# A change to a kernel

A Trainium2 kernel in Tile for eight cores. Each change is traced through the code before it is run; then its result is given, and at the end why.

## The inputs

From the reference program:

~~~python
kernel_name = 'mk_seq_postln_d1_jaxref_r8_83b021'
~~~

The reference program's inputs, by name, type and shape, before any split over the cores:

~~~text
L0_attn_embeddings: bfloat16 [8, 512, 128]
L0_attn_W_Q: bfloat16 [128, 128]
L0_attn_W_K: bfloat16 [128, 128]
L0_attn_W_V: bfloat16 [128, 128]
L0_ffn_gate_w: bfloat16 [128, 8]
L0_ffn_gate_b: bfloat16 [8]
L0_ffn_w1: bfloat16 [8, 128, 512]
L0_ffn_b1: bfloat16 [8, 512]
L0_ffn_w2: bfloat16 [8, 512, 128]
L0_ffn_b2: bfloat16 [8, 128]
L0_ffn_ln_g: bfloat16 [128]
L0_ffn_ln_b: bfloat16 [128]
~~~

## The kernel

This version passes the check below.

~~~python
import concourse.bass as bass
import concourse.tile as tile
from concourse import mybir
from concourse.libnrt import (
    PhysicalAddress,
    get_dma_mask_from_physical,
    logical_to_physical_core_id,
)
F32 = mybir.dt.float32
BF16 = mybir.dt.bfloat16
ALU = mybir.AluOpType
ACT = mybir.ActivationFunctionType
AX = mybir.AxisListType
ET = mybir.EngineType
NEG = -1.0e30
EPS = 1e-5
TEMP = 0.9
def input_shard_spec():
    return {"L0_attn_embeddings": (("core_a", "core_b", "hbm"), None, None)}
def _bcast(ap, parts):
    a = ap.unsqueeze(0)
    return a.broadcast_to([parts, *a.shape[1:]])
def kernel(tc, ins, outs):
    nc = tc.nc
    V, S, T, G = nc.vector, nc.scalar, nc.tensor, nc.gpsimd
    emb = ins["L0_attn_embeddings"]
    out = outs[0]
    scale = 1.0 / float(128.0) ** 0.5
    with (
        tc.sbuf_pool(name="const", bufs=1) as cp,
        tc.sbuf_pool(name="work", bufs=4) as wk,
        tc.sbuf_pool(name="hid", bufs=3) as hp,
        tc.psum_pool(name="ps", bufs=1) as ps,
    ):
        uid = [0]
        def bank(n):
            uid[0] += 1
            return ps.tile([128, 512], F32, name=f"b{uid[0]}", offset=2048 * n)
        def bankh(n):
            uid[0] += 1
            return ps.tile([128, 1024], BF16, name=f"b{uid[0]}", offset=2048 * n)
        def big(n):
            uid[0] += 1
            return ps.tile([128, 2, 512], F32, name=f"b{uid[0]}", offset=4096 * n)
        x_sb = cp.tile([128, 4, 128], BF16, name="x_sb")
        wq = cp.tile([128, 128], BF16, name="wq")
        wk_ = cp.tile([128, 128], BF16, name="wk")
        wva = cp.tile([128, 144], BF16, name="wva")
        gw = cp.tile([128, 8], BF16, name="gw")
        gb = cp.tile([1, 8], BF16, name="gb")
        w1 = cp.tile([128, 8, 512], BF16, name="w1")
        w1p = cp.tile([128, 8, 512], BF16, name="w1p")
        w2 = cp.tile([128, 8, 4, 128], BF16, name="w2")
        b2 = cp.tile([16, 2, 128], BF16, name="b2")
        lng = cp.tile([128, 128], BF16, name="lng")
        lnb = cp.tile([128, 128], BF16, name="lnb")
        w1d = ins["L0_ffn_w1"]
        w2d = ins["L0_ffn_w2"]
        def load_w1(es):
            nc.sync.dma_start(out=w1[:, es], in_=w1d[es].rearrange("e d f -> d e f"))
        def load_w2(es):
            nc.sync.dma_start(out=w2[:, es], in_=w2d[es].rearrange("e (p q) d -> p e q d", q=4))
        V.memset(b2[:], 0.0)
        nc.sync.dma_start(out=x_sb[:], in_=emb[0].rearrange("(c p) d -> p c d", p=128))
        nc.sync.dma_start(out=wq[:], in_=ins["L0_attn_W_Q"][:, :])
        nc.sync.dma_start(out=wk_[:], in_=ins["L0_attn_W_K"][:, :])
        nc.sync.dma_start(out=wva[:, 0:128], in_=ins["L0_attn_W_V"][:, :])
        nc.sync.dma_start(out=gw[:], in_=ins["L0_ffn_gate_w"][:, :])
        load_w1(slice(0, 2))
        nc.sync.dma_start(out=gb[:], in_=ins["L0_ffn_gate_b"][:].unsqueeze(0))
        row = cp.tile([128, 4, 512], BF16, name="row")
        for es in (slice(2, 4), slice(4, 6)):
            nc.sync.dma_start(out=row[:, es.start - 2:es.stop - 2], in_=_bcast(w1d[es, 127, :], 128))
            load_w1(es)
        load_w1(slice(6, 8))
        nc.sync.dma_start(out=w1p[127:128].rearrange("o e f -> o (e f)"),
                          in_=ins["L0_ffn_b1"][:, :].rearrange("e f -> (e f)").unsqueeze(0))
        load_w2(slice(0, 2))
        load_w2(slice(2, 4))
        load_w2(slice(4, 8))
        for k in range(2):
            nc.sync.dma_start(out=b2[8 * k:8 * k + 8, k], in_=ins["L0_ffn_b2"][:, :])
        nc.sync.dma_start(out=lnb[:], in_=_bcast(ins["L0_ffn_ln_b"][:], 128))
        nc.sync.dma_start(out=lng[:], in_=_bcast(ins["L0_ffn_ln_g"][:], 128))
        gath = [cp.tile([128, 7, 128], BF16, name=f"gath{c}") for c in range(4)]
        groups = [list(range(8))]
        with (
            tc.collective(replica_groups=groups, shared_outs=[g[:] for g in gath], sems=4) as cc,
            tc.manual_schedule(engines={ET.PE, ET.Activation, ET.DVE, ET.Pool}),
        ):
            recv = cc.sems
            negones = cp.tile([128, 128], BF16, name="negones")
            V.memset(negones[:], -1.0)
            ident = cp.tile([128, 128], BF16, name="ident")
            V.memset(ident[:], 0.0)
            dummy = cp.tile([128, 1], F32, name="dummy")
            V.memset(dummy[:], 0.0)
            S.activation(dummy[:], dummy[:], ACT.Exp)
            G.affine_select(out=ident[:], in_=ident[:], compare_op=ALU.not_equal, fill=1.0,
                            base=0, pattern=[[-1, 128]], channel_multiplier=1)
            wide = negones[:].unsqueeze(1).broadcast_to([128, 2, 128])
            wt = bank(7)
            def warm(k):
                for _ in range(k):
                    T.matmul(wt[:, 0:256].rearrange("p (a b) -> p a b", b=128), negones[:], wide)
            warm(10)
            maskq = cp.tile([128, 128], BF16, name="maskq")
            V.memset(maskq[:], 0.0)
            G.affine_select(out=maskq[:], in_=maskq[:], compare_op=ALU.is_ge, fill=NEG,
                            base=0, pattern=[[-1, 128]], channel_multiplier=1)
            maskk = cp.tile([128, 128], BF16, name="maskk")
            V.memset(maskk[:], 0.0)
            G.affine_select(out=maskk[:], in_=maskk[:], compare_op=ALU.is_ge, fill=NEG,
                            base=0, pattern=[[1, 128]], channel_multiplier=-1)
            a0 = cp.tile([128, 128], BF16, name="a0")
            G.affine_select(out=a0[:], in_=ident[:], compare_op=ALU.not_equal, fill=-1.0,
                            base=-127, pattern=[[0, 128]], channel_multiplier=1)
            ones = cp.tile([128, 128], BF16, name="ones")
            V.memset(ones[:], 1.0)
            mhalf = cp.tile([128, 1], F32, name="mhalf")
            V.memset(mhalf[:], -0.5)
            va = cp.tile([128, 4, 137], BF16, name="va")
            V.memset(va[:, :, 136:137], 1.0)
            x1b = cp.tile([128, 4, 128], BF16, name="x1b")
            V.memset(x1b[:, :, 127:128], 1.0)
            tieb = cp.tile([128, 8], F32, name="tieb")
            for e in range(8):
                V.memset(tieb[:, e:e + 1], -1e-6 * e)
            xt = cp.tile([128, 512], BF16, name="xt")
            qt = cp.tile([128, 512], BF16, name="qt")
            kt = cp.tile([128, 512], BF16, name="kt")
            for a in range(2):
                xt_ps = bankh(a)
                hs = slice(a * 256, a * 256 + 256)
                for b in range(2):
                    T.transpose(xt_ps[:, b * 128:(b + 1) * 128], x_sb[:, 2 * a + b, :], ident[:])
                (V.tensor_copy if a == 0 else S.copy)(xt[:, hs], xt_ps[:, 0:256])
            warm(2)
            for a in range(2):
                hs = slice(a * 256, a * 256 + 256)
                q_ps = bank(2 + 2 * a)
                T.matmul(q_ps[:, 0:256], wq[:], xt[:, hs])
                S.copy(qt[:, hs], q_ps[:, 0:256])
                k_ps = bank(3 + 2 * a)
                T.matmul(k_ps[:, 0:256], wk_[:], xt[:, hs])
                V.tensor_copy(kt[:, hs], k_ps[:, 0:256])
            xe = cp.tile([128, 4, 136], F32, name="xe")
            G.tensor_copy(xe[:, :, 0:128], x_sb[:])
            sp = [None] * 4
            m = [wk.tile([128, 1], F32, name="m") for _ in range(4)]
            dg = [wk.tile([128, 128], BF16, name="dg") for _ in range(4)]
            pt = [wk.tile([128, 512], BF16, name="pt") for _ in range(4)]
            def qi(i):
                return qt[:, i * 128:(i + 1) * 128]
            def s_mm(i):
                n = (i + 1) * 128
                T.matmul(sp[i][0], qi(i), kt[:, 0:n], start=True, stop=False)
                T.matmul(sp[i][0][:, n - 128:n], ident[:], maskq[:], start=False, stop=True)
            def s_max(i):
                V.reduce_max(m[i][:], sp[i][0], axis=AX.X)
                V.tensor_scalar(dg[i][:], ident[:], m[i][:], None, ALU.mult)
            def st_mm(i):
                st = sp[i][1]
                for j in range(i + 1):
                    sj = st[:, j * 128:(j + 1) * 128]
                    T.matmul(sj, kt[:, j * 128:(j + 1) * 128], qi(i), start=True, stop=False)
                    if j == i:
                        T.matmul(sj, ident[:], maskk[:], start=False, stop=False)
                    T.matmul(sj, negones[:], dg[i][:], start=False, stop=True)
            def exps(i):
                S.activation(pt[i][:, 0:(i + 1) * 128], sp[i][1], ACT.Exp, scale=scale)
            def prep(e, wp):
                T.matmul(wp, a0[:], w1[:, e, :])
            def prep_out(e, wp):
                S.copy(w1p[0:127, e, :], wp[0:127])
            w1q = w1p[:].rearrange("d e (p q) -> d e q p", q=4)
            def s_bank(n, i):
                return bank(n)[:, 0:(i + 1) * 128]
            def prep1(e, n):
                wp = bank(n)
                prep(e, wp[:])
                prep_out(e, wp[:])
            wvt_ps = bankh(6)
            T.transpose(wvt_ps[:, 0:128], wva[:, 0:128], ident[:])
            wvt = cp.tile([128, 128], BF16, name="wvt")
            S.copy(wvt[:], wvt_ps[:, 0:128])
            G.tensor_copy(wva[:, 136:144], gw[:])
            sp[0] = (s_bank(0, 0), s_bank(4, 0))
            sp[1] = (s_bank(1, 1), s_bank(5, 1))
            s_mm(0)
            s_max(0)
            s_mm(1)
            s_max(1)
            sm_ps = bank(6)
            T.matmul(sm_ps[:, 0:8], wvt[:], gw[:])
            T.matmul(sm_ps[:, 8:16], ones[:], gw[:])
            T.matmul(sm_ps[:, 16:24], ones[0:1, :], gb[:])
            S.copy(wva[:, 128:136], sm_ps[:, 0:8])
            csgb = cp.tile([128, 16], F32, name="csgb")
            S.copy(csgb[:], sm_ps[:, 8:24])
            G.tensor_tensor(csgb[:, 8:16], csgb[:, 8:16], tieb[:], ALU.add)
            def sub(e):
                G.tensor_tensor(w1p[0:127, e, :], w1[0:127, e, :], row[0:127, e - 2, :], ALU.subtract)
            for e in range(2, 5):
                sub(e)
            prep1(0, 3)
            sp[2] = (s_bank(2, 2), s_bank(0, 2))
            s_mm(2)
            s_max(2)
            st_mm(0)
            exps(0)
            sp[3] = (s_bank(3, 3), s_bank(1, 3))
            s_mm(3)
            def vproj(a):
                v_ps = bank(6 + a)
                for b in range(2):
                    c = 2 * a + b
                    T.matmul(v_ps[:, b * 144:b * 144 + 144], xt[:, c * 128:(c + 1) * 128], wva[:])
                v3 = v_ps[:, 0:288].rearrange("p (b n) -> p b n", b=2)
                S.copy(va[:, 2 * a:2 * a + 2, 0:136], v3[:, :, 0:136])
                S.copy(xe[:, 2 * a:2 * a + 2, 128:136], v3[:, :, 136:144])
            vproj(0)
            st_mm(1)
            exps(1)
            y = cp.tile([128, 4, 136], F32, name="y")
            mv = cp.tile([128, 4, 2], F32, name="mv")
            rstd = cp.tile([128, 4], F32, name="rstd")
            x1T = cp.tile([128, 4, 128], BF16, name="x1T")
            logit = cp.tile([128, 4, 8], F32, name="logit")
            m8 = cp.tile([128, 4, 8], F32, name="m8")
            p = cp.tile([128, 4, 8], F32, name="p")
            acc = cp.tile([128, 4, 128], F32, name="acc")
            xb = cp.tile([128, 4, 128], F32, name="xb")
            op = [None] * 4
            def pv(i, n):
                op[i] = bank(n)
                for j in range(i + 1):
                    T.matmul(op[i][:, 0:137], pt[i][:, j * 128:(j + 1) * 128], va[:, j, :],
                             start=(j == 0), stop=(j == i))
            def ln1(i):
                V.scalar_tensor_tensor(y[:, i, :], xe[:, i, :], op[i][:, 136:137], op[i][:, 0:136],
                                       ALU.mult, ALU.add)
                er2 = wk.tile([128, 1], F32, name="er2")
                V.tensor_scalar(er2[:], op[i][:, 136:137], EPS, op[i][:, 136:137], ALU.mult, ALU.mult)
                yield
                bs = wk.tile([128, 6], F32, name="bs")
                V.bn_stats(bs[:], y[:, i, 0:128])
                yield
                V.bn_aggr(mv[:, i, :], bs[:])
                yield
                ve = wk.tile([128, 1], F32, name="ve")
                V.tensor_scalar(ve[:], mv[:, i, 1:2], er2[:], None, ALU.add)
                G.tensor_tensor(rstd[:, i:i + 1], ve[:], mhalf[:], ALU.pow)
                yield
                V.tensor_scalar(x1b[:, i, 0:127], y[:, i, 0:127], mv[:, i, 0:1], rstd[:, i:i + 1],
                                ALU.subtract, ALU.mult)
                yield
            def x1t_mm(i, n, copy):
                tp = bankh(n)
                T.transpose(tp[:, 0:128], x1b[:, i, :], ident[:])
                copy(x1T[:, i, :], tp[:, 0:128])
            def gate(a, n0, n1):
                t2 = slice(2 * a, 2 * a + 2)
                sh = [128, 2, 8]
                cs = csgb[:, 0:8].unsqueeze(1).broadcast_to(sh)
                gbb = csgb[:, 8:16].unsqueeze(1).broadcast_to(sh)
                lg = logit[:, t2, :]
                V.tensor_tensor(lg, cs, mv[:, t2, 0:1].broadcast_to(sh), ALU.mult)
                yield
                V.tensor_tensor(lg, y[:, t2, 128:136], lg, ALU.subtract)
                yield
                V.tensor_tensor(lg, lg, rstd[:, t2].unsqueeze(2).broadcast_to(sh), ALU.mult)
                yield
                V.tensor_tensor(lg, lg, gbb, ALU.add)
                yield
                for i in (2 * a, 2 * a + 1):
                    V.max(m8[:, i, :], logit[:, i, :])
                yield
                nb = wk.tile([128, 2], F32, name="nb")
                V.tensor_tensor(nb[:], m8[:, t2, 0], m8[:, t2, 1], ALU.add)
                kp = wk.tile(sh, F32, name="kp")
                V.tensor_tensor(kp[:], lg, m8[:, t2, 1:2].broadcast_to(sh), ALU.is_ge)
                yield
                z = wk.tile(sh, F32, name="z")
                V.scalar_tensor_tensor(z[:], lg, 2.0, nb[:].unsqueeze(2).broadcast_to(sh), ALU.mult, ALU.subtract)
                th = wk.tile(sh, F32, name="th")
                S.activation(th[:], z[:], ACT.Tanh, scale=0.5 / TEMP)
                yield
                V.tensor_scalar(th[:], th[:], 0.5, 0.5, ALU.mult, ALU.add)
                yield
                V.tensor_tensor(p[:, t2, :], kp[:], th[:], ALU.mult)
                pb = wk.tile([128, 16], BF16, name="pb")
                V.tensor_tensor(pb[:].rearrange("p (a e) -> p a e", a=2), kp[:], th[:], ALU.mult)
                yield
                tp = bankh(n0)
                T.transpose(tp[0:16, 0:128], pb[:], ident[:])
                pT = wk.tile([16, 128], BF16, name="pT")
                V.tensor_copy(pT[:], tp[0:16, 0:128])
                yield
                bp = bank(n1)
                T.matmul(bp[:, 0:256], pT[:], b2[:].rearrange("k a d -> k (a d)"))
                V.tensor_copy(acc[:, t2, :], bp[:, 0:256].rearrange("p (a d) -> p a d", a=2))
                yield
            def resid(i):
                G.tensor_scalar(xb[:, i, :], y[:, i, 0:128], mv[:, i, 0:1], rstd[:, i:i + 1], ALU.subtract, ALU.mult)
                G.tensor_tensor(xb[:, i, :], xb[:, i, :], lnb[:], ALU.add)
            w1q = w1p[:].rearrange("d e (p q) -> d e q p", q=4)
            hps, hsb = {}, {}
            def ffn1(i, a, n):
                h_ps = big(n)
                for b in range(2):
                    for f in range(4):
                        T.matmul(h_ps[:, b, f * 128:(f + 1) * 128], w1q[:, 2 * a + b, f, :], x1T[:, i, :])
                h = hp.tile([128, 2, 512], BF16, name="h")
                S.activation(h[:], h_ps[:], ACT.Gelu)
                hsb[i, a] = h
            yb = {}
            def ffn2(i, a, n):
                h = hsb[i, a]
                y_ps = bank(n)
                for b in range(2):
                    e = 2 * a + b
                    for f in range(4):
                        T.matmul(y_ps[:, b * 128:(b + 1) * 128], h[:, b, f * 128:(f + 1) * 128], w2[:, e, f, :],
                                 start=(f == 0), stop=(f == 3))
                yb[i, a] = y_ps
            def combine(i, a):
                for b in range(2):
                    e = 2 * a + b
                    V.scalar_tensor_tensor(acc[:, i, :], yb[i, a][:, b * 128:(b + 1) * 128], p[:, i, e:e + 1],
                                           acc[:, i, :], ALU.mult, ALU.add)
            def stats(src):
                bs = wk.tile([128, 6], F32, name="bs")
                V.bn_stats(bs[:], src)
                yield
                mv2 = wk.tile([128, 2], F32, name="mv2")
                V.bn_aggr(mv2[:], bs[:])
                yield
                ve = wk.tile([128, 1], F32, name="ve")
                V.tensor_scalar(ve[:], mv2[:, 1:2], EPS, None, ALU.add)
                rs2 = wk.tile([128, 1], F32, name="rs2")
                G.tensor_tensor(rs2[:], ve[:], mhalf[:], ALU.pow)
                return mv2, rs2
            def finish(i):
                t = wk.tile([128, 128], F32, name="t")
                mv2, rs2 = yield from stats(acc[:, i, :])
                V.scalar_tensor_tensor(t[:], acc[:, i, :], mv2[:, 0:1], lng[:], ALU.subtract, ALU.mult)
                yield
                V.scalar_tensor_tensor(t[:], t[:], rs2[:], xb[:, i, :], ALU.mult, ALU.add)
                yield
                mv3, rs3 = yield from stats(t[:])
                yield
                res = wk.tile([128, 128], BF16, name="res")
                V.tensor_scalar(res[:], t[:], mv3[:, 0:1], rs3[:], ALU.subtract, ALU.mult)
                ts = slice(i * 128, (i + 1) * 128)
                for arm in tc.SwitchCoreId([ET.Pool, ET.SP], n=256):
                    rank = arm.logical % 8
                    base = arm.logical - rank
                    if rank:
                        dst = logical_to_physical_core_id(base, arm.node_id_4)
                        pa = PhysicalAddress.from_phys(dst, node_id=arm.node_id_4)
                        cc.remote_dma(
                            gath[i][:, rank - 1], res[:], remote_sem=recv[i], pid=pa.pnc, routing_id=pa.rid,
                            dma_engine_mask=get_dma_mask_from_physical(arm.pa.phys, dst),
                        )
                    else:
                        cc.wait_entry_barrier(synchronizes=[gath[i][:]])
                        nc.sync.dma_start(out=out[0, ts], in_=res[:])
                        inc = sum(
                            get_dma_mask_from_physical(
                                logical_to_physical_core_id(base + k, arm.node_id_4), arm.pa.phys
                            ).bit_count()
                            for k in range(1, 8)
                        )
                        cc.wait_inc(recv[i], inc, acquire=[gath[i][:]])
                        nc.sync.dma_start(out=out[1:8, ts].rearrange("r p d -> p r d"), in_=gath[i][:])
                yield
            def run(*gens):
                live = list(gens)
                while live:
                    for g in list(live):
                        if next(g, g) is g:
                            live.remove(g)
            def some(queue, k):
                while queue and k:
                    if next(queue[0], queue) is queue:
                        queue.pop(0)
                    else:
                        k -= 1
            L = [ln1(i) for i in range(4)]
            def go(g, k=1):
                for _ in range(k):
                    next(g, None)
            def prepa(e, n):
                wp = bank(n)
                prep(e, wp[:])
                return wp[:]
            vproj(1)
            prep1(1, 4)
            pv(0, 6)
            st_mm(2)
            exps(2)
            s_max(3)
            pv(1, 7)
            st_mm(3)
            exps(3)
            S.activation(dummy[:], dummy[:], ACT.Gelu)
            go(L[0], 2)
            go(L[1])
            go(L[0], 2)
            go(L[1], 3)
            go(L[0])
            x1t_mm(0, 2, V.tensor_copy)
            pv(2, 4)
            pv(3, 5)
            go(L[1])
            sub(5)
            w6 = prepa(6, 6)
            w7 = prepa(7, 7)
            prep_out(6, w6)
            x1t_mm(1, 3, V.tensor_copy)
            ffn1(0, 0, 0)
            prep_out(7, w7)
            ffn1(1, 0, 1)
            g0, g1 = gate(0, 4, 5), gate(1, 6, 7)
            go(L[2])
            go(g0)
            go(L[2])
            go(g0)
            go(L[3])
            go(g0)
            go(L[2])
            go(g0)
            go(L[2])
            go(g0)
            go(L[3])
            go(g0)
            go(L[3])
            go(g0)
            go(L[3])
            ffn1(0, 1, 0)
            ffn2(0, 0, 6)
            go(g0, 4)
            combine(0, 0)
            ffn1(1, 1, 1)
            ffn2(1, 0, 7)
            go(L[2])
            combine(1, 0)
            go(L[3])
            x1t_mm(2, 6, V.tensor_copy)
            ffn1(0, 2, 2)
            ffn2(0, 1, 6)
            go(g1, 2)
            combine(0, 1)
            go(g1, 2)
            x1t_mm(3, 7, V.tensor_copy)
            ffn1(1, 2, 0)
            ffn2(1, 1, 7)
            go(g1, 2)
            combine(1, 1)
            go(g1, 2)
            ffn1(0, 3, 1)
            ffn2(0, 2, 6)
            go(g1)
            combine(0, 2)
            ffn1(1, 3, 2)
            ffn2(1, 2, 7)
            combine(1, 2)
            go(g1)
            ffn1(2, 0, 0)
            ffn2(0, 3, 6)
            combine(0, 3)
            go(g1)
            for i in range(4):
                resid(i)
            queue = [finish(0)]
            some(queue, 2)
            ffn1(2, 1, 1)
            ffn2(1, 3, 7)
            combine(1, 3)
            queue.append(finish(1))
            some(queue, 4)
            steps = [(i, a) for i in range(4) for a in range(4)]
            for n in range(8, 16):
                if n < 14:
                    ffn1(*steps[n + 2], (n + 0) % 3)
                ffn2(*steps[n], 6 + n % 2)
                combine(*steps[n])
                some(queue, 4)
                if steps[n][1] == 3:
                    queue.append(finish(steps[n][0]))
            some(queue, 99)
~~~

## The check

Each version is built for the chip and then run in the instruction-level simulator with its race detector on. The run must end, and the outputs must be finite and agree with the reference within bounds. A version can fail by a data race, a semaphore race, a deadlock, NaN or inf, wrong values, a read of memory that it has not written, or a refusal by the build. The simulator fills memory that was never written with NaN and refuses most reads of bytes that still belong to an earlier tile. Tile gives a tile its slot at its first write; tiles of one tag take their slots in the order in which the code first writes them, while other ready work may be reordered; a deadlock over slots is found when the kernel is built.

## Change 1, to the kernel above

~~~diff
--- before.py
+++ after.py
@@ -66,12 +66,13 @@
         nc.sync.dma_start(out=wk_[:], in_=ins["L0_attn_W_K"][:, :])
         nc.sync.dma_start(out=wva[:, 0:128], in_=ins["L0_attn_W_V"][:, :])
         nc.sync.dma_start(out=gw[:], in_=ins["L0_ffn_gate_w"][:, :])
-        load_w1(slice(0, 2))
-        nc.sync.dma_start(out=gb[:], in_=ins["L0_ffn_gate_b"][:].unsqueeze(0))
-        row = cp.tile([128, 4, 512], BF16, name="row")
-        for es in (slice(2, 4), slice(4, 6)):
-            nc.sync.dma_start(out=row[:, es.start - 2:es.stop - 2], in_=_bcast(w1d[es, 127, :], 128))
+        load_w1(slice(0, 1))
+        row = cp.tile([128, 5, 512], BF16, name="row")
+        for es in (slice(1, 3), slice(3, 6)):
+            nc.sync.dma_start(out=row[:, es.start - 1:es.stop - 1], in_=_bcast(w1d[es, 127, :], 128))
             load_w1(es)
+            if es.start == 1:
+                nc.sync.dma_start(out=gb[:], in_=ins["L0_ffn_gate_b"][:].unsqueeze(0))
         load_w1(slice(6, 8))
         nc.sync.dma_start(out=w1p[127:128].rearrange("o e f -> o (e f)"),
                           in_=ins["L0_ffn_b1"][:, :].rearrange("e f -> (e f)").unsqueeze(0))
@@ -200,17 +201,15 @@
             S.copy(csgb[:], sm_ps[:, 8:24])
             G.tensor_tensor(csgb[:, 8:16], csgb[:, 8:16], tieb[:], ALU.add)
             def sub(e):
-                G.tensor_tensor(w1p[0:127, e, :], w1[0:127, e, :], row[0:127, e - 2, :], ALU.subtract)
-            for e in range(2, 5):
+                G.tensor_tensor(w1p[0:127, e, :], w1[0:127, e, :], row[0:127, e - 1, :], ALU.subtract)
+            for e in range(1, 4):
                 sub(e)
-            prep1(0, 3)
+            prep1(0, 7)
             sp[2] = (s_bank(2, 2), s_bank(0, 2))
             s_mm(2)
             s_max(2)
             st_mm(0)
             exps(0)
-            sp[3] = (s_bank(3, 3), s_bank(1, 3))
-            s_mm(3)
             def vproj(a):
                 v_ps = bank(6 + a)
                 for b in range(2):
@@ -222,6 +221,8 @@
             vproj(0)
             st_mm(1)
             exps(1)
+            sp[3] = (s_bank(3, 3), s_bank(1, 3))
+            s_mm(3)
             y = cp.tile([128, 4, 136], F32, name="y")
             mv = cp.tile([128, 4, 2], F32, name="mv")
             rstd = cp.tile([128, 4], F32, name="rstd")
@@ -299,7 +300,11 @@
                 yield
                 bp = bank(n1)
                 T.matmul(bp[:, 0:256], pT[:], b2[:].rearrange("k a d -> k (a d)"))
-                V.tensor_copy(acc[:, t2, :], bp[:, 0:256].rearrange("p (a d) -> p a d", a=2))
+                bpv = bp[:, 0:256].rearrange("p (a d) -> p a d", a=2)
+                if a == 0:
+                    V.tensor_tensor(acc[:, t2, :], bpv, acc[:, t2, :], ALU.add)
+                else:
+                    V.tensor_copy(acc[:, t2, :], bpv)
                 yield
             def resid(i):
                 G.tensor_scalar(xb[:, i, :], y[:, i, 0:128], mv[:, i, 0:1], rstd[:, i:i + 1], ALU.subtract, ALU.mult)
@@ -315,41 +320,66 @@
                 S.activation(h[:], h_ps[:], ACT.Gelu)
                 hsb[i, a] = h
             yb = {}
-            def ffn2(i, a, n):
+            def ffn2(i, a, n, n2=None):
                 h = hsb[i, a]
                 y_ps = bank(n)
+                yb[i, a] = ys = [y_ps[:, 0:128], y_ps[:, 128:256] if n2 is None else bank(n2)[:, 0:128]]
                 for b in range(2):
                     e = 2 * a + b
                     for f in range(4):
-                        T.matmul(y_ps[:, b * 128:(b + 1) * 128], h[:, b, f * 128:(f + 1) * 128], w2[:, e, f, :],
+                        T.matmul(ys[b], h[:, b, f * 128:(f + 1) * 128], w2[:, e, f, :],
                                  start=(f == 0), stop=(f == 3))
-                yb[i, a] = y_ps
-            def combine(i, a):
+            def combine(i, a, g=None):
                 for b in range(2):
                     e = 2 * a + b
-                    V.scalar_tensor_tensor(acc[:, i, :], yb[i, a][:, b * 128:(b + 1) * 128], p[:, i, e:e + 1],
-                                           acc[:, i, :], ALU.mult, ALU.add)
-            def stats(src):
+                    if e == 0 and i < 2:
+                        V.tensor_scalar(acc[:, i, :], yb[i, a][b], p[:, i, e:e + 1], None, ALU.mult)
+                    else:
+                        V.scalar_tensor_tensor(acc[:, i, :], yb[i, a][b], p[:, i, e:e + 1],
+                                               acc[:, i, :], ALU.mult, ALU.add)
+                    if b == 0 and g is not None:
+                        go(g)
+            epst = cp.tile([128, 1], F32, name="epst")
+            V.memset(epst[:], EPS)
+            def moments(src):
                 bs = wk.tile([128, 6], F32, name="bs")
                 V.bn_stats(bs[:], src)
                 yield
                 mv2 = wk.tile([128, 2], F32, name="mv2")
                 V.bn_aggr(mv2[:], bs[:])
                 yield
+                return mv2
+            def rsqrt(mv2):
                 ve = wk.tile([128, 1], F32, name="ve")
                 V.tensor_scalar(ve[:], mv2[:, 1:2], EPS, None, ALU.add)
                 rs2 = wk.tile([128, 1], F32, name="rs2")
                 G.tensor_tensor(rs2[:], ve[:], mhalf[:], ALU.pow)
-                return mv2, rs2
+                return rs2
             def finish(i):
                 t = wk.tile([128, 128], F32, name="t")
-                mv2, rs2 = yield from stats(acc[:, i, :])
-                V.scalar_tensor_tensor(t[:], acc[:, i, :], mv2[:, 0:1], lng[:], ALU.subtract, ALU.mult)
-                yield
-                V.scalar_tensor_tensor(t[:], t[:], rs2[:], xb[:, i, :], ALU.mult, ALU.add)
-                yield
-                mv3, rs3 = yield from stats(t[:])
-                yield
+                u = wk.tile([128, 128], F32, name="u")
+                mv2 = yield from moments(acc[:, i, :])
+                if i < 3:
+                    rs2 = rsqrt(mv2)
+                    V.scalar_tensor_tensor(u[:], acc[:, i, :], mv2[:, 0:1], lng[:], ALU.subtract, ALU.mult)
+                    yield
+                    V.scalar_tensor_tensor(t[:], u[:], rs2[:], xb[:, i, :], ALU.mult, ALU.add)
+                    yield
+                    mv3 = yield from moments(t[:])
+                    rs3 = rsqrt(mv3)
+                    yield
+                else:
+                    sg = wk.tile([128, 1], F32, name="sg")
+                    S.activation(sg[:], mv2[:, 1:2], ACT.Sqrt, bias=epst[:])
+                    V.scalar_tensor_tensor(u[:], acc[:, i, :], mv2[:, 0:1], lng[:], ALU.subtract, ALU.mult)
+                    e2 = wk.tile([128, 1], F32, name="e2")
+                    V.tensor_scalar(e2[:], mv2[:, 1:2], EPS, EPS, ALU.add, ALU.mult)
+                    V.scalar_tensor_tensor(t[:], xb[:, i, :], sg[:], u[:], ALU.mult, ALU.add)
+                    mv3 = yield from moments(t[:])
+                    sg3 = wk.tile([128, 1], F32, name="sg3")
+                    S.activation(sg3[:], mv3[:, 1:2], ACT.Sqrt, bias=e2[:])
+                    rs3 = wk.tile([128, 1], F32, name="rs3")
+                    V.reciprocal(rs3[:], sg3[:])
                 res = wk.tile([128, 128], BF16, name="res")
                 V.tensor_scalar(res[:], t[:], mv3[:, 0:1], rs3[:], ALU.subtract, ALU.mult)
                 ts = slice(i * 128, (i + 1) * 128)
@@ -396,7 +426,6 @@
                 prep(e, wp[:])
                 return wp[:]
             vproj(1)
-            prep1(1, 4)
             pv(0, 6)
             st_mm(2)
             exps(2)
@@ -405,88 +434,117 @@
             st_mm(3)
             exps(3)
             S.activation(dummy[:], dummy[:], ACT.Gelu)
-            go(L[0], 2)
+            go(L[0], 3)
             go(L[1])
-            go(L[0], 2)
+            go(L[0])
             go(L[1], 3)
             go(L[0])
-            x1t_mm(0, 2, V.tensor_copy)
             pv(2, 4)
             pv(3, 5)
-            go(L[1])
-            sub(5)
             w6 = prepa(6, 6)
             w7 = prepa(7, 7)
             prep_out(6, w6)
+            prep_out(7, w7)
+            x1t_mm(0, 2, V.tensor_copy)
+            ffn1(0, 0, 0)
+            go(L[1])
+            sub(4)
+            sub(5)
             x1t_mm(1, 3, V.tensor_copy)
-            ffn1(0, 0, 0)
-            prep_out(7, w7)
             ffn1(1, 0, 1)
-            g0, g1 = gate(0, 4, 5), gate(1, 6, 7)
+            g0, g1 = gate(0, 4, 5), gate(1, 7, 7)
+            go(g0)
             go(L[2])
             go(g0)
+            go(g0)
             go(L[2])
             go(g0)
+            go(L[2])
+            go(g0)
             go(L[3])
             go(g0)
             go(L[2])
-            go(g0)
-            go(L[2])
-            go(g0)
-            go(L[3])
-            go(g0)
-            go(L[3])
             go(g0)
             go(L[3])
             ffn1(0, 1, 0)
             ffn2(0, 0, 6)
-            go(g0, 4)
+            go(L[3])
+            go(g0, 2)
             combine(0, 0)
+            go(L[3])
+            go(g0)
             ffn1(1, 1, 1)
             ffn2(1, 0, 7)
+            combine(1, 0)
             go(L[2])
-            combine(1, 0)
+            go(g0)
             go(L[3])
             x1t_mm(2, 6, V.tensor_copy)
             ffn1(0, 2, 2)
             ffn2(0, 1, 6)
             go(g1, 2)
             combine(0, 1)
-            go(g1, 2)
             x1t_mm(3, 7, V.tensor_copy)
             ffn1(1, 2, 0)
             ffn2(1, 1, 7)
-            go(g1, 2)
+            go(g1, 3)
             combine(1, 1)
-            go(g1, 2)
             ffn1(0, 3, 1)
             ffn2(0, 2, 6)
-            go(g1)
+            go(g1, 2)
             combine(0, 2)
             ffn1(1, 3, 2)
             ffn2(1, 2, 7)
+            go(g1)
             combine(1, 2)
-            go(g1)
+            for i in range(4):
+                resid(i)
             ffn1(2, 0, 0)
             ffn2(0, 3, 6)
+            go(g1, 2)
             combine(0, 3)
-            go(g1)
-            for i in range(4):
-                resid(i)
-            queue = [finish(0)]
-            some(queue, 2)
+            F = [finish(i) for i in range(4)]
             ffn1(2, 1, 1)
             ffn2(1, 3, 7)
-            combine(1, 3)
-            queue.append(finish(1))
-            some(queue, 4)
-            steps = [(i, a) for i in range(4) for a in range(4)]
-            for n in range(8, 16):
-                if n < 14:
-                    ffn1(*steps[n + 2], (n + 0) % 3)
-                ffn2(*steps[n], 6 + n % 2)
-                combine(*steps[n])
-                some(queue, 4)
-                if steps[n][1] == 3:
-                    queue.append(finish(steps[n][0]))
-            some(queue, 99)
+            go(F[0])
+            combine(1, 3, F[0])
+            go(g1)
+            ffn1(2, 2, 2)
+            ffn2(2, 0, 6)
+            go(F[1])
+            go(F[0])
+            combine(2, 0, F[1])
+            ffn1(2, 3, 0)
+            ffn2(2, 1, 7)
+            go(F[0])
+            go(F[1])
+            combine(2, 1, F[0])
+            ffn1(3, 0, 1)
+            ffn2(2, 2, 6)
+            go(F[0])
+            go(F[1])
+            combine(2, 2, F[0])
+            ffn1(3, 1, 2)
+            ffn2(2, 3, 7)
+            go(F[0])
+            go(F[1])
+            combine(2, 3, F[1])
+            ffn1(3, 2, 0)
+            ffn2(3, 0, 6)
+            go(F[2])
+            combine(3, 0, F[2])
+            go(F[1])
+            ffn1(3, 3, 1)
+            ffn2(3, 1, 7)
+            go(F[1])
+            go(F[2])
+            combine(3, 1)
+            ffn2(3, 2, 6)
+            go(F[2])
+            combine(3, 2, F[2])
+            ffn2(3, 3, 7, 5)
+            go(F[2])
+            S.activation(dummy[:], dummy[:], ACT.Sqrt)
+            combine(3, 3, F[2])
+            go(F[2], 9)
+            go(F[3], 20)
~~~

### Trace

1. Hunks in order.
 - Loads: `w1` now comes as experts 0, 1–2, 3–5, 6–7. `row` grows from 4 to 5 experts with index `es.start - 1`, and `gb` is loaded after the first row group.
 - `sub` indexes `row[e - 1]` and runs for 1..3. `prep1(0, 7)` moves to bank 7, and `s_mm(3)` moves after `exps(1)`.
 - `gate`: for a = 0 the bias product is added to `acc`.
 - `ffn2` takes an optional second bank. `combine` initialises `acc` for i < 2 and may step a generator. `epst` is new.
 - `stats` is split into `moments` and `rsqrt`. `finish` gains tag `u`, and for i = 3 tags `sg`, `e2`, `sg3`, `rs3`.
 - `prep1(1, 4)` goes. The tail order is rewritten, with g1 on bank 7 twice and F[0..3].

2. Row and w1p coverage. Slice 1:3 fills `row[0:2]` and 3:6 fills `row[2:5]`; `sub` reads `row[e - 1]`, so e = 1 reads 0 and e = 5 reads 4. Writers of `w1p[0:127]` are `prep1(0)`, `sub(1..3)`, `sub(4)`, `sub(5)` and `prep_out` for 6 and 7. All eight experts are written, each before its `ffn1`: `ffn1(0, 0, 0)` needs 0 and 1, `ffn1(0, 1, 0)` needs 2 and 3, and `ffn1(0, 2, 2)` needs 4 and 5. Row 127 still comes from the `L0_ffn_b1` load. Expert 1 changes from the `a0` matmul to a subtraction of row 127, which is the same arithmetic: `a0` is the identity with partition 127 set to -1.

3. Early PSUM banks. Is bank 7 free for `prep1(0, 7)`? `wt` is last touched in `warm(2)`, earlier on the same queue. `vproj(1)` is the next user of bank 7, after `prep_out(0)` has read it. `s_mm(3)` writes bank 3, whose `k_ps` was copied into `kt`; `s_max(3)` still follows it. `sp[3][1]` in bank 1 is first written in `st_mm(3)`, after `s_max(1)`.

4. Middle banks. `pv(0, 6)` and `pv(1, 7)` are read only in step 1 of L[0] and L[1], before `prepa(6, 6)` and `prepa(7, 7)`. `pv(2, 4)` and `pv(3, 5)` follow `exps(0)` and `exps(1)`. `x1t_mm(0, 2)` follows `s_max(2)`, and `ffn1(0, 0, 0)` over banks 0–1 follows `exps(2)` and `exps(3)`. `x1t_mm(1, 3)` is copied before `ffn1(1, 0, 1)` takes banks 2–3.

5. Generator counts. L[0] takes 3, 1, 1, and L[1] takes 1, 3, 1. Each therefore reaches its fifth step, the `x1b` write, before its transpose. g0 takes steps 1, 2, 3, 4, 5, 6, 7 before `ffn1(0, 1, 0)`, then 8 and 9, then 10, then 11. L[2] does 1 to 4, then 5 after `combine(1, 0)`; L[3] reaches 4 after `combine(0, 0)` and 5 just before `x1t_mm(2, 6)`. The g0 transpose takes bank 4 and its matmul bank 5, whose `op[2]` and `op[3]` were read in the first steps of L[2] and L[3].

6. Does the gate add to `acc` before `acc` holds anything? g0's step 9 writes `p[:, t2, :]`, then `combine(0, 0)` runs `V.tensor_scalar(acc[:, i, :], yb[i, a][b], p[:, i, e:e + 1], None, ALU.mult)` for e = 0. `combine(1, 0)` does the same for token block 1. Only then does g0's step 11 run `V.tensor_tensor(acc[:, t2, :], bpv, acc[:, t2, :], ALU.add)`. Both halves are written. One input is PSUM and the other SBUF, so the limit of one PSUM tensor input per VectorE instruction in the Trainium skill (PSUM) is kept.

7. g1. Calls 2, 3, 2, 1 bring it to 8; 2 more do 9 and 10 after `ffn2(0, 3, 6)`; the last does 11. Step 10 transposes into bank 7 after `combine(1, 2)` read it, and `pT` copies it out before `ffn2(1, 3, 7)` writes. Step 11 takes bank 7 again after `combine(1, 3, F[0])`. It copies into `acc[:, 2:4]` before `combine(2, 0)`, whose `p` came from step 9. Its inputs from L[2] and L[3], `y`, `mv` and `rstd`, were complete before the first g1 call.

8. FFN buffers. The `ffn1` sequence uses big slots 0, 1, 0, 1, 2, 0, 1, 2, 0, 1, 2, 0, 1, 2, 0, 1. Each reuse follows the Gelu that drained the slot, and slot 2 first comes after g0 left banks 4 and 5. Tag `h` has 3 slots: `ffn1` number k is followed by `ffn2` number k-2, so number k needs only number k-3 to be done. At the last trips `ffn1(3, 3, 1)` precedes `ffn2(3, 1, 7)`, and `ffn2(3, 0, 6)` is already issued. `ffn2(3, 3, 7, 5)` uses bank 7 after `combine(3, 1)` and bank 5 after the Gelu of `ffn1(3, 1, 2)`. Elsewhere two complete groups share a bank sequentially, so the second `start` clears bits of a finished sum, not data.

9. `finish` steps for i < 3: 1 bn_stats, 2 bn_aggr, 3 `rs2` and `u`, 4 `t`, 5 bn_stats, 6 bn_aggr, 7 `rs3`, 8 send. F[0] gets 1 and 2 around `combine(1, 3)`, 3 before `combine(2, 0)`, 4 and 5 around `combine(2, 1)`, 6 and 7 around `combine(2, 2)`, and 8 next. F[1] starts after `combine(1, 3)`, and its 8 comes before `combine(3, 1)`. F[2] starts after `combine(2, 3)`, and `go(F[2], 9)` supplies 8. F[3] runs after `combine(3, 3)`. Thus every `acc[:, i, :]` is final when read, and `resid` wrote `xb` earlier.

10. Can the four slots of tag `mv2` lock? Writes run F0, F1, F0, F1, F2, F2, F3, F3. The fifth needs the first, last read in F[0] step 3; the sixth needs the second, read in F[1] step 3. The seventh and eighth need those last read by F[0] and F[1] step 8. All lie earlier in program order. Tag `rs2` has six writes; the fifth follows F[0] step 4 and the sixth F[1] step 4. `t`, `u` and `res` are four each. No cycle.

11. Arithmetic of i = 3. With sg = sqrt(var + EPS), `t` holds sg times the former sum, so its variance scales by sg squared. `e2` = (var + EPS)·EPS is sg²·EPS, and the reciprocal of sqrt(var3 + e2) gives the same normalised value. `epst` is set by `V.memset(epst[:], EPS)` before use, and both biases are [128,1] F32, a bias form ScalarE takes. Sqrt's ULP budget is loose, yet the Trainium skill (ScalarE) measures at most 58 ULP on [1,2), tiny beside a BF16 output. `dummy` holds a positive finite value for Sqrt.

12. Sends. The order of `recv[0]` to `recv[3]` and the increment count are unchanged, and each `res` has its own slot. Rank 0 waits on peers, and no printed line makes a peer wait on rank 0's data. Growth is mainly 1 KiB for `row` and 2 KiB for `u`, so a space sum is unnecessary. `go` is defined before `combine` is first called.

13. Weighing: nothing found fails. The riskiest new access is the read of `acc` in g0's last step, closed by the `tensor_scalar` in `combine(0, 0)` and `combine(1, 0)` ahead of it. The next is double use of bank 7 by g1, closed by the `pT` copy and `combine(1, 3, F[0])`. The forecast is that the version should pass.

Verdict before the run: it passes the check (chance of passing: 89 in 100).

### Result

The version passed the check.

## Why change 1 passed

A near version deadlocked:

~~~text
concourse.bass_interp.DeadlockException: Deadlock detected!
Tile b49_632 (needed by I-633, InstMatmult from kernel.py::297) is waiting for a slot of tag 'offset=12288 bytes=2048 bufs=1 align_bytes=32' of pool 'ps' (bufs=1); all of that tag's slots are held by b48_620.
If the tiles on a line above must be live at the same time, raise bufs= for their tag or give some of them another tag.
If tiles on the same bytes must be live at the same time, give one of them other bytes, for example with offset= or a larger ring window.
Core 0, ins I-635, InstTensorCopy from kernel.py::299 deadlocked waiting for instruction I-633, InstMatmult from kernel.py::297 to complete in instruction I-635
[cut]
~~~

From that version to this one:

~~~diff
--- before.py
+++ after.py
@@ -301,5 +301,9 @@
                 bp = bank(n1)
                 T.matmul(bp[:, 0:256], pT[:], b2[:].rearrange("k a d -> k (a d)"))
-                V.tensor_tensor(acc[:, t2, :], bp[:, 0:256].rearrange("p (a d) -> p a d", a=2), acc[:, t2, :], ALU.add)
+                bpv = bp[:, 0:256].rearrange("p (a d) -> p a d", a=2)
+                if a == 0:
+                    V.tensor_tensor(acc[:, t2, :], bpv, acc[:, t2, :], ALU.add)
+                else:
+                    V.tensor_copy(acc[:, t2, :], bpv)
                 yield
             def resid(i):
@@ -329,5 +333,5 @@
                 for b in range(2):
                     e = 2 * a + b
-                    if e == 0:
+                    if e == 0 and i < 2:
                         V.tensor_scalar(acc[:, i, :], yb[i, a][b], p[:, i, e:e + 1], None, ALU.mult)
                     else:
@@ -449,5 +453,5 @@
             x1t_mm(1, 3, V.tensor_copy)
             ffn1(1, 0, 1)
-            g0, g1 = gate(0, 4, 5), gate(1, 6, 7)
+            g0, g1 = gate(0, 4, 5), gate(1, 7, 7)
             go(g0)
             go(L[2])
@@ -505,4 +509,5 @@
             go(F[0])
             combine(1, 3, F[0])
+            go(g1)
             ffn1(2, 2, 2)
             ffn2(2, 0, 6)
@@ -510,5 +515,4 @@
             go(F[0])
             combine(2, 0, F[1])
-            go(g1)
             ffn1(2, 3, 0)
             ffn2(2, 1, 7)
~~~

The likeliest place to break was the tenth call of `g1`. It runs in `go(g1, 2)`, between `ffn2(0, 3, 6)` and `combine(0, 3)`. Calls 2, 3, 2 and 1 bring `g1` to 8, so these two do 9 and 10. Call 10 issues `T.transpose(tp[0:16, 0:128], pb[:], ident[:])` and then `V.tensor_copy(pT[:], tp[0:16, 0:128])`.

Here `gate(1, 7, 7)` puts `tp` in bank 7. Its last tile, from `ffn2(1, 2, 7)`, was already read by `combine(1, 2)`, and the next, from `ffn2(1, 3, 7)`, comes later.

The near version had `gate(1, 6, 7)`. Its message names `offset=12288`, which is 2048 × 6, so bank 6. By the `uid` count the 48th PSUM tile is the output of `ffn2(0, 3, 6)` and the 49th is this `tp`, so the holder b48_620 is that output. I-633 is then the transpose and I-635 the `pT` copy. The copy stands ahead of `combine(0, 3)` on VectorE, the only reader that can free bank 6, so the wait closes on itself.

The kernel before the change also used bank 6. There call 10 followed `combine(0, 2)` and preceded `ffn2(0, 3, 6)`, so the bank was free.

The deciding rule comes from the message: a slot with `bufs=1` is not given out while its holder lives. The held issue order comes from `tc.manual_schedule`.

The trace in hindsight. The forecast was right. Step 7 decided it: it counted the `g1` calls, put the tenth after `ffn2(0, 3, 6)`, and found bank 7 already read by `combine(1, 2)`. It did not say that bank 6 would have locked there, but it closed the access that matters. Recounts agree: g0 reaches 7, 9, 10, 11; the `ffn1` slots run as listed; `mv2` has 8 writes and `rs2` 6; `row` grows 1 KiB and `u` takes 2 KiB. The pass settles, for the check, the slot orders of steps 8 and 10 and the Sqrt path of step 11; it settles nothing about the chip. No deciding step rested on left-out lines.

To carry over. When a change moves generator calls in a manually scheduled kernel with fixed PSUM offsets, recount which call opens each bank. Where the read freeing that bank's last tile and the read of the new one are on the same engine, check that the freeing read stands earlier.
